# A change to a kernel

A Trainium2 kernel in raw Bass. Each change is traced through the code before it is run; then its result is given, and at the end why.

## The inputs

From the reference program:

~~~python
kernel_name = 'mk_xattn_seq_d4_seqx_r4_3291c4'
~~~

The reference program's inputs, by name, type and shape:

~~~text
x: float32 [16, 128, 256]
ctx_768: float32 [16, 128, 192]
mask_BxS2_if1: int32 [16, 128]
L0_xattn_ln1_g: float32 [256]
L0_xattn_ln1_b: float32 [256]
L0_xattn_a1_Wq: float32 [256, 1024]
L0_xattn_a1_Wk: float32 [256, 1024]
L0_xattn_a1_Wv: float32 [256, 1024]
L0_xattn_a1_Wo: float32 [1024, 256]
L0_xattn_a1_bo: float32 [256]
L0_xattn_ln2_g: float32 [256]
L0_xattn_ln2_b: float32 [256]
L0_xattn_a2_Wq: float32 [256, 1024]
L0_xattn_a2_Wk: float32 [192, 1024]
L0_xattn_a2_Wv: float32 [192, 1024]
L0_xattn_a2_Wo: float32 [1024, 256]
L0_xattn_a2_bo: float32 [256]
L0_xattn_ln3_g: float32 [256]
L0_xattn_ln3_b: float32 [256]
L0_xattn_ff_Wp: float32 [256, 2048]
L0_xattn_ff_bp: float32 [2048]
L0_xattn_ff_Wo: float32 [1024, 256]
L0_xattn_ff_bo: float32 [256]
L1_xattn_Wq: float32 [256, 2048]
L1_xattn_Wk: float32 [192, 2048]
L1_xattn_Wv: float32 [192, 2048]
L1_xattn_Wo: float32 [2048, 256]
L1_xattn_gamma: float32 [256]
L1_xattn_beta: float32 [256]
L2_xattn_Wq: float32 [256, 1024]
L2_xattn_Wk: float32 [192, 1024]
L2_xattn_Wv: float32 [192, 1024]
L2_xattn_Wo: float32 [1024, 256]
L2_xattn_bo: float32 [256]
L2_xattn_gamma: float32 [256]
L2_xattn_beta: float32 [256]
L3_xattn_Wq1: float32 [256, 1024]
L3_xattn_Wk1: float32 [256, 1024]
L3_xattn_Wv1: float32 [256, 1024]
L3_xattn_Wo1: float32 [1024, 256]
L3_xattn_bo1: float32 [256]
L3_xattn_Wq2: float32 [256, 1024]
L3_xattn_Wk2: float32 [192, 1024]
L3_xattn_Wv2: float32 [192, 1024]
L3_xattn_Wo2: float32 [1024, 256]
L3_xattn_bo2: float32 [256]
L3_xattn_Wp: float32 [256, 2048]
L3_xattn_bp: float32 [2048]
L3_xattn_W2: float32 [1024, 256]
L3_xattn_b2: float32 [256]
L3_xattn_g1: float32 [256]
L3_xattn_be1: float32 [256]
L3_xattn_g2: float32 [256]
L3_xattn_be2: float32 [256]
L3_xattn_g3: float32 [256]
L3_xattn_be3: float32 [256]
~~~

## The kernel

This version passes the check below. Parts that the changes do not touch are left out, as marked.

~~~python
from contextlib import ExitStack
import concourse.bass as bass
from concourse import mybir
ALU = mybir.AluOpType
ACT = mybir.ActivationFunctionType
F32 = mybir.dt.float32
F32R = mybir.dt.float32r
I32 = mybir.dt.int32
AX_X = mybir.AxisListType.X
P = 128
B = 16
D = 256
# ... lines 13 to 20 left out
GROUPS = B // 2
GT = 2 * P
# ... lines 23 to 25 left out
CH = 1024
SELF, CROSS, FF, L1 = "self", "cross", "ff", "l1"
KIND = [SELF, CROSS, FF, L1, CROSS, SELF, CROSS, FF]
LAST = len(KIND) - 1
L1PH = KIND.index(L1)
# ... lines 31 to 53 left out
PREP_USES = [4 if k == CROSS and CROSS not in KIND[:n] else 2 for n, k in enumerate(KIND)]
# ... lines 55 to 65 left out
def opens(g):
    return isinstance(g, int) and g == 0
# ... lines 68 to 72 left out
    after = later(ph, g, left, 1)
# ... lines 74 to 79 left out
    after = later(ph, g, left, 2 if opens(g) else 1)
# ... lines 81 to 96 left out
    return (n - (KIND[ph] == FF)) * body_uses(ph, LOOP)
def context_uses(ph):
# ... lines 99 to 105 stand in the diff
for _p in range(LAST + 1):
    G_BASE.append(_n + opening_uses(_p))
    _n = G_BASE[-1] + loop_uses(_p, GROUPS - 2) + body_uses(_p, 1) + body_uses(_p, 0)
# ... lines 109 to 132 left out
def build(nc, t, out):
    with ExitStack() as ctx:
        def sb(name, shape, dt=F32):
            return ctx.enter_context(nc.sbuf_tensor(name, shape, dt))
        def sem(name):
            return ctx.enter_context(nc.semaphore(name))
        X = sb("X", [P, B, D])
        XB = sb("XB", [P, 2, D])
        WAh, WAl = sb("WAh", [P, 6 * CH], F32R), sb("WAl", [P, 6 * CH], F32R)
# ... lines 142 to 145 left out
        hTh, hTl = sb("hTh", [P, 2, GT], F32R), sb("hTl", [P, 2, GT], F32R)
        hTf = sb("hTf", [P, 2, GT])
        cRaw = sb("cRaw", [P, 2, 2 * P])
        cTh, cTl = sb("cTh", [P, 2, GT], F32R), sb("cTl", [P, 2, GT], F32R)
        Z = sb("Z", [P, 2, D])
        Pr = sb("Pr", [P, 4, 4 * P])
        PT = sb("PT", [P, 2, 4 * P])
        ident = sb("ident", [P, P])
# ... lines 154 to 175 left out
        mask_rows = big[:, 24 * GT:24 * GT + B * P].bitcast(I32)
# ... lines 177 to 186 left out
        NA = 12 * P
        psS = [ctx.enter_context(nc.psum_tensor(f"psS{i}", [P, 512], F32)) for i in range(4)]
        psO = [ctx.enter_context(nc.psum_tensor(f"psO{i}", [P, 512], F32)) for i in range(2)]
        psG = [ctx.enter_context(nc.psum_tensor(f"psG{i}", [P, 512], F32)) for i in range(2)]
# ... lines 191 to 196 left out
        first_loaded = [sem(f"first_loaded_{w}") for w in "qkvo"]
        left_loaded, left_rounded, left_split = sem("left_loaded"), sem("left_rounded"), sem("left_split")
# ... lines 199 to 204 stand in the diff
        context_loaded = sem("context_loaded")
        mask_loaded = sem("mask_loaded")
        stored = sem("stored")
# ... lines 208 to 213 stand in the diff
        wa_rounded, wa_split = sem("wa_rounded"), sem("wa_split")
        wb_rounded, wb_split = sem("wb_rounded"), sem("wb_split")
        g_full = sem("g_full")
        m_full, merged = sem("m_full"), sem("merged")
        g_drained = [sem("g_drained0"), sem("g_drained1")]
        ln_step = sem("ln_step")
        z_ready = sem("z_ready")
        x_turned = sem("x_turned")
# ... lines 222 to 250 left out
        def rows_of(ph):
# ... lines 252 to 261 left out
            for n in (1, 2):
                to = raw[:, 2 * n * CH:(2 * n + 2) * CH].rearrange("p (c n) -> p c n", c=2)
# ... lines 264 to 276 left out
            return before(B_CHUNKS, ph) + chunks
        def rounded_due(ph, c):
# ... lines 279 to 284 stand in the diff
        def ahead_due(ph, tiles):
            return 8 * sum(k == FF for k in KIND[:ph]) + tiles
        def o_parts(O, o):
            return O[:, :].rearrange("p (b n) -> p b n", b=2)[:, :, o * GT:(o + 1) * GT]
        def product_parts(W, n):
            h, e = n % H1, n % 2
            ps = psS[n % 4]
            if n < H1:
                to = W[:, 0:2 * NA].rearrange("p (c n) -> p c n", c=2)
# ... lines 294 to 296 left out
            at = 2 * NA + H1 * D + (h // 2) * D
            parts = [(W[:, 2 * NA + h * D:2 * NA + (h + 1) * D], ps[:, 0:D])]
            return parts + [(W[:, at:at + D], ps[:, D:2 * D])] if e else parts
        blocks = [nc.dram_tensor(f"blocks_{w}", (P, 2 * H1, n, 32), F32, kind="Internal").ap()
                  for w, n in (("q", D // 32), ("k", DC // 32), ("v", DC // 32))]
        def weight_turns():
            moves = [(q_turned[n], raw_q1[:, chunk(n)], (raw_loaded, raw_due(L1PH))) for n in range(4)]
            moves += [(k_turned[:, chunk(n)], raw_k1[:, chunk(n)], (raw_loaded, raw_due(L1PH))) for n in range(3)]
            for n in range(3):
                a, b = 2 * DC * V_HEADS[n], 2 * DC * V_HEADS[n + 1]
                to = raw[:, 5 * CH + a:5 * CH + b] if n < 2 else big[:, 0:b - a]
                moves.append((to, raw_v1[:, a:b], (big_loaded, 32)))
            return moves
        WEIGHT_TURNS = 10
# ... lines 311 to 318 stand in the diff
        def chunk(c):
            return slice(c * CH, (c + 1) * CH)
        def half_chunk(c, half):
            return slice(c * CH + half * 512, c * CH + (half + 1) * 512)
        def opened(count):
            return not (isinstance(count, int) and count == 0)
        def groups(eng, body, ph, first=True):
# ... lines 326 to 332 left out
        def _(sp):
# ... lines 334 to 336 left out
            def load_context(ph, g):
                n = context_preps_before(ph, g)
                src = t["ctx_768"][bass.ds(2 * g, 2), :, :].rearrange("b p n -> p b n")
# ... lines 340 to 352 left out
            def body(ph, g, left):
# ... lines 354 to 367 left out
                if ph == LAST:
                    for n in (0, 1) if opens(g) else (g,):
                        sp.wait_ge(merged, merges_before(ph, n) + 2)
# ... lines 371 to 373 left out
            sp.dma_start(X[:, 0:2, :], xs[:, 0:2, :]).then_inc(x_loaded, 16)
            for n, ((to, src), loaded) in enumerate(zip(rows_of(0), first_loaded)):
                if n == 0:
                    sp.dma_start(to[:, :, 0:512], src[:, :, 0:512]).then_inc(left_loaded, 16)
                    to, src = to[:, :, 512:CH], src[:, :, 512:CH]
                sp.dma_start(to, src).then_inc(loaded, 16)
                if n == 1:
                    sp.dma_start(X[:, 2:4, :], xs[:, 2:4, :]).then_inc(x_second_loaded, 16)
            sp.dma_start(X[:, 4:B, :], xs[:, 4:B, :]).then_inc(x_rest_loaded, 16)
# ... lines 383 to 390 stand in the diff
                    fetch_context(1)
                if attends(ph):
                    body(ph, 0, LOOP)
                if ph < LAST and ph + 1 != L1PH + 1:
                    if KIND[ph] != L1:
# ... lines 396 to 402 stand in the diff
                    sp.wait_ge(ahead_lo, ahead_due(ph, 8))
                    sp.dma_start(raw_v1, blocks[2].rearrange("p h j a -> p (h j a)")).then_inc(big_loaded, 16)
                    sp.dma_start(raw_o1, t["L1_xattn_Wo"].rearrange("(c p) n -> p c n", p=P)).then_inc(big_loaded, 16)
# ... lines 406 to 413 stand in the diff
        def _(pool):
            pool.memset(ident[:, :], 0.0).then_inc(ident_ready, 1)
            pool.wait_ge(ident_ready, 1)
            pool.affine_select(out=ident[:, :], in_=ident[:, :], compare_op=ALU.not_equal, fill=1.0, base=0,
# ... lines 418 to 466 left out
        def _(act):
            act.dma_start(norm_cols[:, :, :, :], t["norm_columns"]).then_inc(norms_loaded, 16)
            act.dma_start(hid_cols[:, :, :], t["hidden_bias_columns"]).then_inc(params_loaded, 16)
            act.dma_start(bo_rows[:, :, :], t["bias_rows"].partition_broadcast(P)).then_inc(params_loaded, 16)
            def round_chunk(ph, c):
                to = WAl if stacked(ph, c) else WAh
                act.activation(to[:, chunk(c)], raw[:, chunk(c)], ACT.Copy).then_inc(wa_rounded, 1)
# ... lines 474 to 490 stand in the diff
                ps = psG[k]
                act.wait_ge(g_full, use + 1)
                if KIND[ph] == L1:
                    act.activation(cA[:, b * P:(b + 1) * P], ps[:, 0:P], ACT.Copy).then_inc(c_turned, 1)
                else:
                    if not opens(g):
                        act.wait_ge(context_kept, 32 * g)
                    act.activation(cTh[:, :, b * P:(b + 1) * P], ps[:, 0:GT].rearrange("p (c n) -> p c n", c=2),
# ... lines 499 to 505 stand in the diff
            def exps(ph, g, i, scores):
                qb = quads_before(ph, g)
# ... lines 508 to 523 left out
            def drain_k(u, use):
                act.wait_ge(g_full, use + 1)
                act.activation(K[:, 2 * u:2 * u + 2, :], psG[1][:, :].rearrange("p (f n) -> p f n", f=2),
                               ACT.Copy).then_inc(g_drained[1], 1)
            def drain_v(ph, half, use):
                act.wait_ge(g_full, use + 1)
                act.activation(V[:, 1, half * 512:(half + 1) * 512], psG[1][:, :], ACT.Copy,
                               scale=V_SCALE[ph]).then_inc(g_drained[1], 1)
            def project(ph, use):
                for u in range(4):
# ... lines 534 to 536 left out
                    if ph and u != 1:
# ... lines 538 to 540 left out
                        else:
                            act.wait_ge(g_full, G_BASE[ph] - opening_uses(ph))
# ... lines 543 to 545 left out
                drain_k(1, use + 5)
                if KIND[ph] == CROSS:
                    turn_second(ph)
# ... lines 549 to 561 stand in the diff
                p0 = 12 if proj else 8
                for u in range(2):
                    if proj and opens(g):
                        if u == 0:
                            drain_q(proj[0], 0, ub)
                            round_b(ph, 0)
                            drain_k(0, ub + 1)
                            round_b(ph, 1)
                        else:
                            drain_q(proj[0], 1, ub + 2)
                            drain_k(1, ub + 3)
# ... lines 573 to 602 left out
                if proj:
                    drain_v(proj[0], 0, ub + 9)
# ... lines 605 to 608 left out
                if proj:
                    exps(*proj, 0, psS[0])
                    exps(*proj, 1, psS[1])
                    drain_v(proj[0], 1, ub + 11)
                else:
                    drain_hidden(7, ub + 7)
                order = tail_order(nxt)
# ... lines 616 to 622 stand in the diff
                        exps(*proj, 2 + int(use[1]), psS[2 + int(use[1])])
# ... lines 624 to 629 left out
            def drain_hidden(m, use):
                act.wait_ge(g_full, use + 1)
                act.activation(HT[:, m, :], psG[m % 2][:, :], ACT.Copy).then_inc(g_drained[m % 2], 1)
# ... lines 633 to 641 left out
            def mlp(ph, g, left):
                nxt, ub = prepared(ph, g, left), uses_before(ph, g)
# ... lines 644 to 711 left out
            def drain_turned(ph, g, i):
                act.wait_ge(t_full, quads_before(ph, g) + i + 1)
                act.activation(PT[:, i % 2, :], psS[0][:, :], ACT.Copy).then_inc(pt_ready, 1)
            def drain_t(u, use, k):
                act.wait_ge(g_full, use + 1)
                act.activation(TT[:, 2 * u:2 * u + 2, :], psG[k][:, :].rearrange("p (m n) -> p m n", m=2),
                               ACT.Copy, scale=D1 ** -0.5).then_inc(g_drained[k], 1)
            def round_product(n):
                act.wait_ge(pre_full, n + 1)
                for to, of in product_parts(WAh, n):
                    ins = act.activation(to, of, ACT.Copy)
                ins.then_inc(pre_hi, 1)
            bodies = {SELF: attention, CROSS: attention, FF: mlp, L1: reassociated}
            act.wait_ge(left_loaded, 16)
# ... lines 726 to 732 stand in the diff
            act.wait_ge(first_loaded[1], 16)
            for c in range(2, 4):
                round_chunk(0, c)
            for ph in range(len(KIND)):
                if KIND[ph] == L1:
# ... lines 738 to 741 left out
                    act.activation(cA[:, :].rearrange("p (b n) -> p b n", b=2),
                                   psO[0][:, :].rearrange("p (b n) -> p b n", b=2)[:, :, 0:P], ACT.Copy).then_inc(c_turned, 2)
                    for u in range(6):
# ... lines 745 to 751 stand in the diff
                groups(act, bodies[KIND[ph]], ph)
        @block.vector
        def _(dve):
# ... lines 755 to 784 left out
            def norm_part(ph, g, n):
                done = LN_STEPS * norms_before(ph, g)
                if KIND[ph] == L1:
                    if n == 0:
                        for b in range(2):
                            dve.tensor_copy(Z[:, b:b + 1, :], X[:, bass.ds(2 * g + b, 1), :]).then_inc(z_ready, 1)
                elif n == 0:
                    for b in range(2):
                        dve.bn_stats(stats[:, b, :], X[:, bass.ds(2 * g + b, 1), :].rearrange("p b n -> p (b n)")).then_inc(ln_step, 1)
                elif n < NORM_PARTS - 1:
                    moments_part(ln_step, done + 2, stats, means[:, :], rstd, sa, sc, ve[:, :], n - 1)
                else:
                    dve.wait_ge(ln_step, done + LN_STEPS)
                    for b in range(2):
                        dve.tensor_scalar(Z[:, b:b + 1, :], X[:, bass.ds(2 * g + b, 1), :], means[:, b:b + 1], rstd[:, 3, b:b + 1],
                                          ALU.subtract, ALU.mult).then_inc(z_ready, 1)
# ... lines 801 to 803 left out
            def turn_x_batch(ph, g, b, use, k):
                dve.wait_ge(g_full, use + 1)
                x_low(ph, g, b, psG[k]).then_inc(g_drained[k], 1)
            def turn_second(ph, b):
                dve.wait_ge(second_full, 2 * (ph > 0) + b + 1)
                x_low(ph, 1, b, psO[b]).then_inc(second_split, 1)
            def x_low(ph, g, b, ps):
                r, done = 2 * (GROUPS * ph + g), 4 * norms_before(ph, g)
                cols = slice(b * P, (b + 1) * P)
                dve.wait_ge(x_turned, r + b + 1)
                if KIND[ph] == L1:
                    return dve.tensor_tensor(hTl[:, :, cols], ps[:, 0:GT].rearrange("p (c n) -> p c n", c=2),
                                             hTh[:, :, cols].bitcast(F32), ALU.subtract)
                for c in range(2):
# ... lines 818 to 824 stand in the diff
                dve.wait_ge(g_full, use + 1)
                dve.wait_ge(c_turned, 2 * context_preps_before(ph, g) + b + 1)
                if KIND[ph] == L1:
                    dve.tensor_copy(cB[0:DB, b, 0, :], ps[0:DB, P:2 * P])
                    dve.tensor_copy(cB[DB:P, b, 1, :], ps[DB:P, P:2 * P]).then_inc(g_drained[k], 1)
                else:
                    dve.tensor_tensor(cTl[:, :, cols], ps[:, 0:GT].rearrange("p (c n) -> p c n", c=2),
                                      cTh[:, :, cols].bitcast(F32), ALU.subtract).then_inc(g_drained[k], 1)
            def turn_x(ph, g, first):
                for b in range(2):
                    turn_x_batch(ph, g, b, first[0] + b, (first[1] + b) % 2)
# ... lines 836 to 857 left out
            def reciprocals(ph, g, i):
                dve.wait_ge(exp_done, quads_before(ph, g) + i + 1)
                dve.reciprocal(rsum[:, i % 4, :], esum[:, i % 4, :]).then_inc(rsum_ready, 1)
# ... lines 861 to 867 left out
            def residual(ph, g, b):
                dve.wait_ge(m_full, merges_before(ph, g) + b + 1)
                dve.wait_ge(xb_ready, norms_before(ph, g) + 1)
                dve.tensor_tensor(X[:, bass.ds(2 * g + b, 1), :], psO[b][:, 0:D].unsqueeze(1), XB[:, b:b + 1, :],
                                  ALU.add).then_inc(merged, 1)
# ... lines 873 to 877 left out
            def drain_k(u, use, k=1):
                dve.wait_ge(g_full, use + 1)
                dve.tensor_copy(K[:, 2 * u:2 * u + 2, :], psG[k][:, :].rearrange("p (f n) -> p f n", f=2)).then_inc(g_drained[k], 1)
            def drain_q(ph, u, use):
                dve.wait_ge(g_full, use + 1)
                dve.tensor_scalar(Q[:, 2 * u:2 * u + 2, :], psG[0][:, :].rearrange("p (f n) -> p f n", f=2), Q_SCALE[ph], None,
                                  ALU.mult).then_inc(g_drained[0], 1)
            def drain_v(ph, half, use, b=0):
                dve.wait_ge(g_full, use + 1)
                dve.tensor_scalar(V[:, b, half * 512:(half + 1) * 512], psG[b][:, :], V_SCALE[ph], None,
                                  ALU.mult).then_inc(g_drained[b], 1)
            def project(ph, use):
# ... lines 890 to 927 stand in the diff
                own_writes(ph, g)
                def norms(start, end):
                    for n in range(start, end):
                        norm_part(*nxt, n)
                drain_turned(ph, g, 0)
                drain_turned(ph, g, 1)
                norms(0, 3)
                drain_turned(ph, g, 2)
                norms(3, 6)
                drain_turned(ph, g, 3)
# ... lines 938 to 946 stand in the diff
                    score_maxima(ph, g, i)
                if proj:
                    drain_q(proj[0], 2, ub + 4)
                    reciprocals(ph, g, 4)
                    drain_k(2, ub + 5)
# ... lines 952 to 1018 left out
            def mlp(ph, g, left):
                nxt, ub = prepared(ph, g, left), uses_before(ph, g)
# ... lines 1021 to 1023 left out
                for m in range(8):
# ... lines 1025 to 1029 left out
                    for n in turns_weights(ph, g, m):
                        to, of, (loaded, due) = weight_turns()[n]
                        dve.wait_ge(loaded, due)
# ... lines 1033 to 1050 stand in the diff
                own_writes(ph, g)
                def low_u(i):
                    j, hi, lo = i % 2, U_hi[i // 2], U_lo[i // 2]
                    cols = slice(j * 512, (j + 1) * 512)
                    dve.wait_ge(u_rounded, 4 * g + i + 1)
                    dve.tensor_tensor(lo[:, cols], psO[0][:, :], hi[:, cols].bitcast(F32), ALU.subtract)
                    cols = slice(CH + j * GT, CH + (j + 1) * GT)
# ... lines 1058 to 1060 left out
                def add_stream(b):
# ... lines 1062 to 1065 left out
                    dve.wait_ge(g_full, ub + use + 1)
                    dve.tensor_tensor(R1[:, b:b + 1, :], psG[k][:, 0:D].unsqueeze(1), X[:, bass.ds(2 * g + b, 1), :],
                                      ALU.add).then_inc(g_drained[k], 1)
                    dve.wait_ge(g_drained[k], halves_before(ph, g) + use // 2 + 1)
                    dve.bn_stats(pstats[:, b, :], R1[:, b, :]).then_inc(post_step, 1)
                def norms(start, end):
# ... lines 1072 to 1077 stand in the diff
                            post_part(g - 1, n)
                reciprocals(ph, g, 0)
# ... lines 1080 to 1090 left out
                reciprocals(ph, g, 2)
                last_norm(5, 7)
                low_u(0)
# ... lines 1094 to 1099 stand in the diff
                if left:
                    norms(0, 6)
# ... lines 1102 to 1107 stand in the diff
                    turn_c_batch(ph, g + 1, 0, ub + at("C0"), 1)
                if left == 1:
# ... lines 1110 to 1115 stand in the diff
                    turn_c_batch(ph, g + 1, 1, ub + at("C1"), 0)
                    copy_context(g + 1)
# ... lines 1118 to 1120 left out
            POST_PARTS = 17
            def post_part(g, n):
                done = POST_STEPS * g + 2
                if n < 14:
                    moments_part(post_step, done, pstats, pmeans[:, :], prstd, psa, psc, pve[:, :], n)
                    return
                done = done + MOMENT_STEPS
                if n == 14:
                    dve.wait_ge(post_step, done)
                for b in range(2):
                    if n == 14:
                        dve.tensor_scalar(R2[:, b, :], R1[:, b, :], pmeans[:, b:b + 1], prstd[:, 3, b:b + 1],
                                          ALU.subtract, ALU.mult).then_inc(post_step, 1)
                    elif n == 15:
                        dve.wait_ge(post_step, done + 1 + b)
                        dve.tensor_tensor(R3[:, b, :], R2[:, b, :], bo_rows[:, L1PH, :], ALU.mult).then_inc(post_step, 1)
                    else:
                        dve.wait_ge(post_step, done + 3 + b)
                        dve.tensor_tensor(X[:, bass.ds(2 * g + b, 1), :], R3[:, b:b + 1, :], bo_rows[:, 8:9, :],
                                          ALU.add).then_inc(post_done, 1)
# ... lines 1141 to 1148 left out
            def low_b(ph, c):
                dve.wait_ge(wb_rounded, wb_due(ph, c + 1))
                dve.tensor_tensor(WBl[:, chunk(c)], raw[:, chunk(6 + c)], WBh[:, chunk(c)].bitcast(F32),
                                  ALU.subtract).then_inc(wb_split, 1)
            def low_chunk(ph, c):
                dve.wait_ge(wa_rounded, rounded_due(ph, c))
                if stacked(ph, c):
                    dve.wait_ge(sign_ready, 2)
                    dve.scalar_tensor_tensor(WAh[:, chunk(c)], WAl[:, chunk(c)].bitcast(F32), lower_minus[:, 0:1],
                                             raw[:, chunk(c)], ALU.mult, ALU.add).then_inc(wa_split, 1)
                else:
                    dve.tensor_tensor(WAl[:, chunk(c)], raw[:, chunk(c)], WAh[:, chunk(c)].bitcast(F32),
                                      ALU.subtract).then_inc(wa_split, 1)
# ... lines 1162 to 1166 left out
            def low_half(c, half, rounded, split):
                dve.wait_ge(rounded, c + 1)
                dve.tensor_tensor(WAl[:, half_chunk(c, half)], raw[:, half_chunk(c, half)],
# ... lines 1170 to 1176 stand in the diff
                low_chunk(0, c)
            for ph in range(len(KIND)):
                if KIND[ph] == L1:
# ... lines 1180 to 1185 left out
                    both = psO[0][:, :].rearrange("p (b n) -> p b n", b=2)
                    dve.tensor_copy(cB[0:DB, :, 0, :], both[0:DB, :, P:2 * P])
# ... lines 1188 to 1194 stand in the diff
                        x_low(ph, 1, b, (psS[0], psO[1])[b]).then_inc(second_x_split, 1)
                    mask_scores(0, 0)
                    masked_maxima(0, 0)
                if attends(ph) and opening_uses(ph):
# ... lines 1199 to 1203 left out
        def _(pe):
# ... lines 1205 to 1210 left out
            def turn_x_batch(ph, g, b, k, free):
                free(k)
                pe.wait_ge(z_ready, 2 * (GROUPS * ph + g) + b + 1)
                for c in range(2):
                    ins = pe.transpose(psG[k % 2][:, c * P:(c + 1) * P], Z[:, b, c * P:(c + 1) * P], ident[:, :])
                ins.then_inc(g_full, 1)
# ... lines 1217 to 1223 left out
            def turn_second(ph):
                for b in range(2):
                    pe.wait_ge(z_ready, 2 * (GROUPS * ph + 1) + b + 1)
                    for c in range(2):
                        ins = pe.transpose(psO[b][:, c * P:(c + 1) * P], Z[:, b, c * P:(c + 1) * P], ident[:, :])
                    ins.then_inc(second_full, 1)
            def turn_x(ph, g, first, free):
                for b in range(2):
                    turn_x_batch(ph, g, b, first + b, free)
# ... lines 1233 to 1235 left out
            def turn_probabilities(ph, g, i):
                qb = quads_before(ph, g)
                ps = psS[0 if KIND[ph] == L1 else i % 4]
# ... lines 1239 to 1244 left out
            def project(ph, u, k, free, keys, opening=False):
                context = KIND[ph] == CROSS and keys
                c0 = 2 * keys
                if ph == 0 and not keys and u < 2 and opening:
                    pe.wait_ge(left_split, 2)
                else:
                    pe.wait_ge(wa_split, wa_due(ph, c0 + 2))
                free(k)
                for f in (2 * u, 2 * u + 1):
                    ps = psG[k % 2][:, (f % 2) * GT:(f % 2 + 1) * GT]
                    for c in range(2):
                        cols = slice((c0 + c) * CH + f * P, (c0 + c) * CH + (f + 1) * P)
                        if context and c == 1:
# ... lines 1258 to 1272 stand in the diff
                        pe.matmul(ps, h[:, 1, tok], WAh[:, cols], start=False, stop=False)
                        ins = pe.matmul(ps, l[:, 1, tok], WAh[:, cols], start=False, stop=True)
                    else:
                        ins = three(ps, h[:, c, tok], l[:, c, tok], WAh[:, cols], WAl[:, cols], c == 0, c == 1)
                ins.then_inc(g_full, 1)
            def scores(ph, g, s):
                if ph or s or not opens(g):
                    pe.wait_ge(exp_done, quads_before(ph, g) + 4 * s)
                for j in range(PAIR * s, PAIR * s + PAIR):
                    for b in range(2):
                        tok = slice(b * P, (b + 1) * P)
                        for p in range(2):
                            for e in range(2):
                                rows = slice(e * HD, (e + 1) * HD)
                                at = (2 * b + p) * P
# ... lines 1288 to 1291 left out
            def attention(ph, g, left):
                proj, nxt = projected(ph, g, left), prepared(ph, g, left)
                hb, qb, ob = halves_before(ph, g), quads_before(ph, g), o_before(ph, g)
                p0 = 12 if proj else 8
                def free(k):
                    bank_free(ph, g, k)
# ... lines 1298 to 1342 left out
                if not proj:
# ... lines 1344 to 1346 left out
                    pe.wait_ge(g_drained[1], hb)
# ... lines 1348 to 1356 left out
                    weigh(2)
                    weigh(3)
# ... lines 1359 to 1365 stand in the diff
                    pe.wait_ge(second_split, 2 * (ph > 0) + 2)
                pe.wait_ge(g_drained[1], hb - turned(proj[0]))
# ... lines 1368 to 1388 left out
            def hidden_tile(ps, m):
                for part in range(2):
                    for c in range(2):
                        at = (2 * c + part) * CH + m * P
# ... lines 1393 to 1395 left out
            def mlp(ph, g, left):
                nxt, hb = prepared(ph, g, left), halves_before(ph, g)
                def free(k):
                    bank_free(ph, g, k)
                for k in (0, 1):
                    pe.wait_ge(g_drained[k], hb)
# ... lines 1402 to 1407 left out
                if nxt and not opens(g):
                    turn_x(*nxt, 0, free)
                pe.wait_ge(wb_split, wb_due(ph, B_CHUNKS[ph]))
                if opens(g):
# ... lines 1412 to 1419 stand in the diff
            def down(ph, hi, lo, b, split, done):
                for m in range(8):
# ... lines 1422 to 1426 left out
            def context_scores(g, i, halves=range(2)):
                b, j = i // 2, i % 2
                tok = slice(b * P, (b + 1) * P)
                ps = l1_ps[i % 3]
# ... lines 1431 to 1441 left out
            def reassociated(ph, g, left):
                nxt, hb = prepared(ph, g, left), halves_before(ph, g)
                qb, ob = quads_before(ph, g), o_before(ph, g)
                at = l1_order(left).index
                def free(k):
                    bank_free(ph, g, k)
# ... lines 1448 to 1514 left out
            def products_of_weights():
                def product(n):
                    h, e, ps = n % H1, n % 2, psS[n % 4]
# ... lines 1518 to 1536 left out
                pe.wait_ge(hidden_done, gh_due(L1PH - 1, GROUPS - 1, 8))
                for n in range(2 * H1):
                    if n == H1:
                        pe.wait_ge(big_loaded, 32)
# ... lines 1541 to 1547 stand in the diff
                    products_of_weights()
                    pe.wait_ge(merged, merges_before(ph, 0))
# ... lines 1550 to 1555 left out
                    def free(k):
                        pe.wait_ge(g_drained[k % 2], first + k // 2)
# ... lines 1558 to 1562 left out
                    for b in range(2):
                        pe.wait_ge(z_ready, 2 * (GROUPS * ph + 1) + b + 1)
# ... lines 1565 to 1571 left out
                    pe.wait_ge(g_drained[0], first + 3)
                    context_scores(0, 0)
# ... lines 1574 to 1596 stand in the diff
    import concourse.bacc as bacc
    from concourse.bass_utils import run_bass_kernel_spmd
    laid_out = {name: inputs[name] for name in ["x", "ctx_768", "mask_BxS2_if1"] + [n for ws in WEIGHTS for n in ws]}
# ... lines 1600 to 1615 left out
~~~

## The check

Each version is built for the chip and then run in the instruction-level simulator with its race detector on. The run must end, and the outputs must be finite and agree with the reference within bounds. A version can fail by a data race, a semaphore race, a deadlock, NaN or inf, wrong values, a read of memory that it has not written, or a refusal by the build. The simulator fills memory that was never written with NaN and refuses most reads of bytes that still belong to an earlier tile.

## Change 1, to the kernel above

~~~diff
--- before.py
+++ after.py
@@ -99,7 +99,7 @@
     return 2 * turned(ph)
 def opening_uses(ph):
     if attends(ph) and not (ph and attends(ph - 1)):
-        return 12 - 4 * (ph == L1PH + 1) + context_uses(ph) + (PREP_USES[ph] if ph == 0 else 0)
+        return 12 - 4 * (ph == L1PH + 1) + context_uses(ph)
     return 6 if KIND[ph] == L1 else 0
 G_BASE = []
 _n = 0
@@ -199,6 +199,7 @@
         raw_loaded = sem("raw_loaded")
         big_loaded = sem("big_loaded")
         blocks_kept = sem("blocks_kept")
+        first_mask_loaded = sem("first_mask_loaded")
         weights_turned = sem("weights_turned")
         first_context, first_context_read = sem("first_context"), sem("first_context_read")
         second_x, second_x_split = sem("second_x"), sem("second_x_split")
@@ -208,6 +209,7 @@
         context_kept, context_back = sem("context_kept"), sem("context_back")
         ident_ready = sem("ident_ready")
         sign_ready = sem("sign_ready")
+        first_full, first_split = sem("first_full"), sem("first_split")
         second_full = sem("second_full")
         second_split = sem("second_split")
         cb_zeroed = sem("cb_zeroed")
@@ -279,6 +281,8 @@
             return wa_due(ph, ((0, 1, 3, 2, 4, 5) if ph and attends(ph - 1) else range(6)).index(c) + 1)
         def stacked(ph, c):
             return KIND[ph] == CROSS and c in (3, 5)
+        def x_tiles(ph, g):
+            return (cTh, cTl) if ph == 0 and opens(g) else (hTh, hTl)
         PARAMS = 2
         def gh_due(ph, g, tiles):
             return (GROUPS - 1) * 8 * sum(k == FF for k in KIND[:ph]) + 8 * (g - 1) + tiles
@@ -311,8 +315,8 @@
         def turns_weights(ph, g, m):
             if ph + 1 != L1PH or not isinstance(g, int):
                 return ()
-            return {GROUPS - 2: {1: (0,), 3: (1,), 5: (2,), 7: (3,)},
-                    GROUPS - 1: {1: (4,), 2: (5,), 3: (6,), 4: (7,), 5: (8,), 6: (9,)}}.get(g, {}).get(m, ())
+            return {GROUPS - 2: {6: (0,), 7: (1, 2)},
+                    GROUPS - 1: {m: (m + 3,) for m in range(7)}}.get(g, {}).get(m, ())
         kept_hi = nc.dram_tensor("kept_hi", (GROUPS, P, 2, GT), F32, kind="Internal").ap()
         kept_lo = nc.dram_tensor("kept_lo", (GROUPS, P, 2, GT), F32, kind="Internal").ap()
         block = ctx.enter_context(nc.Block())
@@ -383,8 +387,7 @@
             for to, name in zip(blocks, WEIGHTS[L1PH]):
                 src = t[name].rearrange("(j b) (h i a) -> i b h j a", b=32, i=4, a=32)
                 for i in range(4):
-                    for j in range(to.shape[2]):
-                        sp.dma_start(to[32 * i:32 * i + 32, :, j, :], src[i, :, :, j, :]).then_inc(blocks_kept, 16)
+                    sp.dma_start(to[32 * i:32 * i + 32, :, :, :], src[i, :, :, :, :]).then_inc(blocks_kept, 16)
             for ph in range(len(KIND)):
                 if attends(ph) and ph and not attends(ph - 1):
                     sp.wait_ge(g_full, G_BASE[ph])
@@ -396,7 +399,7 @@
                         sp.wait_ge(wa_split, wa_due(ph, A_CHUNKS[ph]))
                         sp.wait_ge(wb_split, wb_due(ph, B_CHUNKS[ph]))
                     if ph + 1 == L1PH:
-                        sp.wait_ge(blocks_kept, 16 * 4 * sum(to.shape[2] for to in blocks))
+                        sp.wait_ge(blocks_kept, 16 * 4 * len(blocks))
                     load_weights(ph + 1)
                 if ph + 1 == L1PH:
                     sp.wait_ge(m_full, merges_before(ph, 0))
@@ -406,8 +409,10 @@
                 if ph == L1PH:
                     load_context(ph, 0)
                     sp.wait_ge(pre_full, 2 * H1)
+                    row = t["mask_BxS2_if1"].rearrange("b n -> (b n)").partition_broadcast(P)
+                    sp.dma_start(mask_rows[:, 0:GT], row[:, 0:GT]).then_inc(first_mask_loaded, 16)
+                    sp.dma_start(mask_rows[:, GT:B * P], row[:, GT:B * P]).then_inc(mask_loaded, 16)
                     load_weights(ph + 1)
-                    sp.dma_start(mask_rows, t["mask_BxS2_if1"].rearrange("b n -> (b n)").partition_broadcast(P)).then_inc(mask_loaded, 16)
                 groups(sp, body, ph, not attends(ph))
             sp.wait_ge(stored, 16 * GROUPS)
         @block.gpsimd
@@ -474,17 +479,17 @@
             def turn_second(ph):
                 for b in range(2):
                     act.wait_ge(second_full, 2 * (ph > 0) + b + 1)
-                    x_part(ph, b, psO[b])
-            def turn_x_batch(ph, b, use, k):
+                    x_part(ph, 1, b, psO[b])
+            def turn_x_batch(ph, g, b, use, k):
                 act.wait_ge(g_full, use + 1)
-                x_part(ph, b, psG[k])
-            def x_part(ph, b, ps):
+                x_part(ph, g, b, psG[k])
+            def x_part(ph, g, b, ps):
                 if KIND[ph] == L1:
                     act.activation(hTh[:, :, b * P:(b + 1) * P], ps[:, 0:GT].rearrange("p (c n) -> p c n", c=2),
                                    ACT.Copy).then_inc(x_turned, 1)
                     return
                 for c in range(2):
-                    ins = act.activation(hTh[:, c, b * P:(b + 1) * P], ps[:, c * P:(c + 1) * P], ACT.Identity,
+                    ins = act.activation(x_tiles(ph, g)[0][:, c, b * P:(b + 1) * P], ps[:, c * P:(c + 1) * P], ACT.Identity,
                                          scale=norm_cols[:, ph, 0, c:c + 1], bias=norm_cols[:, ph, 1, c:c + 1])
                 ins.then_inc(x_turned, 1)
             def turn_c_batch(ph, g, b, use, k):
@@ -499,7 +504,7 @@
                                    ACT.Copy).then_inc(c_turned, 1)
             def turn_x(ph, g, first):
                 for b in range(2):
-                    turn_x_batch(ph, b, first[0] + b, (first[1] + b) % 2)
+                    turn_x_batch(ph, g, b, first[0] + b, (first[1] + b) % 2)
             def turn_c(ph, g, first):
                 for b in range(2):
                     turn_c_batch(ph, g, b, first[0] + b, (first[1] + b) % 2)
@@ -549,13 +554,13 @@
                 drain_k(3, use + 7)
                 for i in range(3):
                     exps(ph, 0, i, psS[i])
+                    if i == 1 and KIND[ph] != CROSS:
+                        turn_second(ph)
                 if KIND[ph] == CROSS:
                     drain_v(ph, 1, use + 11)
                     exps(ph, 0, 3, psS[3])
                 else:
                     exps(ph, 0, 3, psS[3])
-                    act.wait_ge(g_full, use + 12)
-                    turn_second(ph)
                     drain_v(ph, 1, use + 11)
             def attention(ph, g, left):
                 ub, proj, nxt = uses_before(ph, g), projected(ph, g, left), prepared(ph, g, left)
@@ -616,7 +621,7 @@
                 for use, k in zip(order, ring_places(order)):
                     if use[0] in "XC":
                         if use[0] == "X":
-                            turn_x_batch(nxt[0], int(use[1]), ub + p0 + k, k % 2)
+                            turn_x_batch(*nxt, int(use[1]), ub + p0 + k, k % 2)
                         else:
                             turn_c_batch(*nxt, int(use[1]), ub + p0 + k, k % 2)
                     if proj and use in ("X0", "X1"):
@@ -726,7 +731,9 @@
             for c in range(2):
                 act.activation(WAh[:, half_chunk(c, 0)], raw[:, half_chunk(c, 0)], ACT.Copy).then_inc(left_rounded, 1)
             act.wait_ge(norms_loaded, 16)
-            turn_x(0, 0, (0, 0))
+            for b in range(2):
+                act.wait_ge(first_full, b + 1)
+                x_part(0, 0, b, psO[b])
             act.wait_ge(first_loaded[0], 16)
             for c in range(2):
                 act.activation(WAh[:, half_chunk(c, 1)], raw[:, half_chunk(c, 1)], ACT.Copy).then_inc(wa_rounded, 1)
@@ -745,7 +752,7 @@
                         drain_t(u, G_BASE[ph] - 6 + u, u % 2)
                     for b in range(2):
                         act.wait_ge(second_x, b + 1)
-                        x_part(ph, b, (psS[0], psO[1])[b])
+                        x_part(ph, 1, b, (psS[0], psO[1])[b])
                     exps(ph, 0, 0, l1_ps[0])
                 if attends(ph) and opening_uses(ph):
                     project(ph, G_BASE[ph] - context_uses(ph) - 12)
@@ -818,7 +825,8 @@
                     dve.tensor_scalar(hTf[:, c, cols], ps[:, c * P:(c + 1) * P], norm_cols[:, ph, 0, c:c + 1],
                                       norm_cols[:, ph, 1, c:c + 1], ALU.mult, ALU.add).then_inc(turn_step, 1)
                 dve.wait_ge(turn_step, done + 2 * b + 2)
-                return dve.tensor_tensor(hTl[:, :, cols], hTf[:, :, cols], hTh[:, :, cols].bitcast(F32),
+                hi, lo = x_tiles(ph, g)
+                return dve.tensor_tensor(lo[:, :, cols], hTf[:, :, cols], hi[:, :, cols].bitcast(F32),
                                          ALU.subtract)
             def turn_c_batch(ph, g, b, use, k):
                 ps, cols = psG[k], slice(b * P, (b + 1) * P)
@@ -890,38 +898,38 @@
                 def norms(start, end):
                     for n in range(start, end):
                         norm_part(ph, 1, n)
+                def last_norm(start, end):
+                    if ph:
+                        for n in range(start, end):
+                            post_part(GROUPS - 1, n)
                 if ph == 0:
                     dve.wait_ge(x_second_loaded, 16)
-                norms(0, 5)
-                norms(5, 8)
-                low_chunk(ph, 4)
-                if ph == 0:
+                    norms(0, 8)
+                    low_chunk(ph, 4)
                     low_chunk(ph, 5)
-                drain_k(0, use + 4, 0)
-                if ph:
+                    drain_k(0, use + 4, 0)
+                    norms(8, 12)
+                    drain_k(2, use + 6, 0)
+                    norms(12, NORM_PARTS)
+                else:
+                    drain_k(0, use + 4, 0)
+                    low_chunk(ph, 4)
                     low_chunk(ph, 5)
-                norms(8, 12)
-                drain_k(2, use + 6, 0)
-                norms(12, NORM_PARTS)
+                    drain_k(2, use + 6, 0)
+                last_norm(0, 4)
                 for i in range(4):
                     score_maxima(ph, 0, i)
                 drain_v(ph, 0, use + 8)
                 reciprocals(ph, 0, 0)
                 drain_v(ph, 0, use + 9, 1)
-                if KIND[ph] == CROSS:
-                    turn_second(ph, 0)
-                    reciprocals(ph, 0, 1)
-                    drain_v(ph, 1, use + 10)
-                    turn_second(ph, 1)
-                    reciprocals(ph, 0, 2)
-                    reciprocals(ph, 0, 3)
-                else:
-                    reciprocals(ph, 0, 1)
-                    drain_v(ph, 1, use + 10)
-                    reciprocals(ph, 0, 2)
-                    reciprocals(ph, 0, 3)
-                    turn_second(ph, 0)
-                    turn_second(ph, 1)
+                last_norm(4, 8)
+                turn_second(ph, 0)
+                reciprocals(ph, 0, 1)
+                drain_v(ph, 1, use + 10)
+                turn_second(ph, 1)
+                reciprocals(ph, 0, 2)
+                last_norm(8, 11)
+                reciprocals(ph, 0, 3)
             def attention(ph, g, left):
                 ub, proj, nxt = uses_before(ph, g), projected(ph, g, left), prepared(ph, g, left)
                 p0 = 12 if proj else 8
@@ -938,9 +946,10 @@
                 if left == 0 and attends(ph + 1):
                     low_chunk(ph + 1, 4)
                 if ph == L1PH + 1 and opens(g):
-                    for n in range(POST_PARTS):
+                    for n in range(11, POST_PARTS):
                         post_part(GROUPS - 1, n)
-                        norms(6 + n, min(7 + n, NORM_PARTS))
+                        norms(n - 5, n - 4)
+                    norms(12, NORM_PARTS)
                 else:
                     norms(6, NORM_PARTS)
                 for i in range(4, 8):
@@ -1033,18 +1042,19 @@
                         if n:
                             dve.wait_ge(weights_turned, n)
                         dve.transpose(to, of).then_inc(weights_turned, 1)
-                    if opens(g) and m in (3, 4):
-                        low_b(ph, m - 3)
-                    first, each = (5, 6) if opens(g) else (0, 3)
-                    if nxt and m >= first:
-                        for n in range(each * (m - first), min(each * (m - first + 1), NORM_PARTS)):
+                    if opens(g) and m in (2, 3):
+                        low_b(ph, m - 2)
+                    parts = (0, 0, 2, 2, 2, 6, 10, 14, 16) if opens(g) else (0, 3, 6, 9, 12, 15, 16, 16, 16)
+                    if nxt:
+                        for n in range(parts[m], parts[m + 1]):
                             norm_part(*nxt, n)
                 if opens(g):
                     residual(ph, 0, 0)
+                    residual(ph, 0, 1)
                 if nxt:
                     turn_x(*nxt, (ub, 0))
-                for n, b in ((0, 1), (1, 0), (1, 1)) if opens(g) else ((g, 0), (g, 1)):
-                    residual(ph, n, b)
+                for b in range(2):
+                    residual(ph, 1 if opens(g) else g, b)
             def reassociated(ph, g, left):
                 nxt, ub, qb = prepared(ph, g, left), uses_before(ph, g), quads_before(ph, g)
                 at = l1_order(left).index
@@ -1072,6 +1082,9 @@
                     if nxt:
                         for n in range(start, end):
                             norm_part(*nxt, n)
+                def second_norms(start, end):
+                    for n in range(start, end):
+                        norm_part(ph + 1, 1, n)
                 def last_norm(start, end):
                     for n in range(start, end):
                         if not opens(g):
@@ -1094,6 +1107,8 @@
                 last_norm(7, 9)
                 reciprocals(ph, g, 3)
                 if left:
+                    if opens(g):
+                        dve.wait_ge(mask_loaded, 16)
                     write_mask(g + 1)
                 low_u(1)
                 last_norm(9, POST_PARTS)
@@ -1102,6 +1117,8 @@
                 low_u(2)
                 if left:
                     norms(6, 16)
+                else:
+                    second_norms(0, 9)
                 add_stream(0)
                 low_u(3)
                 if left:
@@ -1110,6 +1127,7 @@
                     low_chunk(ph + 1, 0)
                 if left == 0:
                     low_chunk(ph + 1, 2)
+                    second_norms(9, NORM_PARTS)
                     low_chunk(ph + 1, 3)
                 add_stream(1)
                 if left:
@@ -1170,7 +1188,9 @@
                                   WAh[:, half_chunk(c, half)].bitcast(F32), ALU.subtract).then_inc(split, 1)
             for c in range(2):
                 low_half(c, 0, left_rounded, left_split)
-            turn_x(0, 0, (0, 0))
+            for b in range(2):
+                dve.wait_ge(first_full, b + 1)
+                x_low(0, 0, b, psO[b]).then_inc(first_split, 1)
             for c in range(2):
                 low_half(c, 1, wa_rounded, wa_split)
             for c in range(2, 4):
@@ -1188,7 +1208,7 @@
                     dve.tensor_copy(cB[DB:P, :, 1, :], both[DB:P, :, P:2 * P]).then_inc(first_context_read, 1)
                     copy_context(0)
                     normalise_tokens(ph, 1)
-                    dve.wait_ge(mask_loaded, 16)
+                    dve.wait_ge(first_mask_loaded, 16)
                     write_mask(0)
                     for b in range(2):
                         dve.wait_ge(second_x, b + 1)
@@ -1258,15 +1278,34 @@
                             pe.matmul(ps, WAh[:, cols], cTh[:, 1, :], start=False, stop=False)
                             ins = pe.matmul(ps, WAh[:, cols], cTl[:, 1, :], start=False, stop=True)
                         else:
-                            h, l = (cTh, cTl) if context else (hTh, hTl)
+                            h, l = (cTh, cTl) if context or (ph == 0 and opening) else (hTh, hTl)
                             ins = three(ps, WAh[:, cols], WAl[:, cols], h[:, c, :], l[:, c, :], c == 0, c == 1)
                 ins.then_inc(g_full, 1)
-            def values(ph, b, half, k, free):
+            def first_project():
+                def pass_of(k, f, w, x, start=False, stop=False):
+                    for c in range(2):
+                        at = c * CH + (2 * k + f) * P
+                        ins = pe.matmul(psG[k][:, f * GT:(f + 1) * GT], w[:, at:at + P], x[:, c, :],
+                                        start=start and c == 0, stop=stop and c == 1)
+                    return ins
+                pe.wait_ge(left_rounded, 2)
+                pe.wait_ge(x_turned, 2)
+                for k in range(2):
+                    pass_of(k, 0, WAh, cTh, start=True)
+                    pe.wait_ge(left_split, 2)
+                    pass_of(k, 0, WAl, cTh)
+                pe.wait_ge(first_split, 2)
+                for k in range(2):
+                    pass_of(k, 0, WAh, cTl, stop=True)
+                    pass_of(k, 1, WAh, cTh, start=True)
+                    pass_of(k, 1, WAl, cTh)
+                    pass_of(k, 1, WAh, cTl, stop=True).then_inc(g_full, 1)
+            def values(ph, b, half, k, free, opening=False):
                 cross = KIND[ph] == CROSS
                 ps, tok = psG[k % 2][:, :], slice(b * P, (b + 1) * P)
                 pe.wait_ge(wa_split, wa_due(ph, 6))
                 free(k)
-                h, l = (cTh, cTl) if cross else (hTh, hTl)
+                h, l = (cTh, cTl) if cross or (ph == 0 and opening) else (hTh, hTl)
                 for c in range(2):
                     cols = slice((4 + c) * CH + half * 512, (4 + c) * CH + (half + 1) * 512)
                     if cross and c == 1:
@@ -1359,7 +1398,7 @@
                     hidden_piece(7)
                     tail()
                     return
-                late = ph == L1PH + 1 and opens(g)
+                late = opens(g) and opening_uses(ph)
                 for i in range(2 if late else 4):
                     turn_probabilities(ph, g, i)
                 if opens(g) and opening_uses(ph):
@@ -1412,8 +1451,7 @@
                     pe.wait_ge(merged, merges_before(ph, 0))
                     for b in range(2):
                         down(ph, Ah, Al, b, ahead_lo, ahead_due(ph, 0))
-                        if b == 0:
-                            turn_x(*nxt, 0, free)
+                    turn_x(*nxt, 0, free)
                 for b in range(2):
                     pe.wait_ge(merged, merges_before(ph, h) + b - 1)
                     down(ph, Oh, Ol, b, gl_done, gh_due(ph, h, 0))
@@ -1541,7 +1579,11 @@
                     product(n)
             bodies = {SELF: attention, CROSS: attention, FF: mlp, L1: reassociated}
             pe.wait_ge(ident_ready, 2)
-            turn_x(0, 0, 0, lambda k: None)
+            for b in range(2):
+                pe.wait_ge(z_ready, b + 1)
+                for c in range(2):
+                    ins = pe.transpose(psO[b][:, c * P:(c + 1) * P], Z[:, b, c * P:(c + 1) * P], ident[:, :])
+                ins.then_inc(first_full, 1)
             for ph in range(len(KIND)):
                 if KIND[ph] == L1:
                     first = (G_BASE[ph] - opening_uses(ph)) // 2
@@ -1574,23 +1616,21 @@
                 if attends(ph) and opening_uses(ph):
                     first = (G_BASE[ph] - context_uses(ph) - 12) // 2
                     def free(k):
-                        pe.wait_ge(g_drained[k % 2], first + k // 2)
+                        if first + k // 2:
+                            pe.wait_ge(g_drained[k % 2], first + k // 2)
                     if ph == 0:
-                        free(1)
-                    for k in range(4 if ph == L1PH + 1 else 0, 7):
+                        first_project()
+                    for k in range(4 if ph == L1PH + 1 else 2 * (ph == 0), 7):
                         if k == 4 and reloaded(ph):
                             pe.wait_ge(context_back, 32 * (reloads_before(ph, 0) + 1))
                         project(ph, k % 4, k, free, k >= 4, True)
                     for k in range(2):
                         pe.wait_ge(g_drained[k], first + 3)
                     scores(ph, 0, 0)
-                    if KIND[ph] == CROSS:
-                        turn_second(ph)
-                    project(ph, 3, 7, free, True)
-                    if KIND[ph] != CROSS:
-                        turn_second(ph)
+                    turn_second(ph)
+                    project(ph, 3, 7, free, True, True)
                     for k in range(8, 12):
-                        values(ph, k % 2, (k - 8) // 2, k, free)
+                        values(ph, k % 2, (k - 8) // 2, k, free, True)
                 groups(pe, bodies[KIND[ph]], ph)
 def kernel(**inputs):
     import numpy as np
~~~

### Trace

1. Hunks in order.
 - `opening_uses` drops `PREP_USES[0]`.
 - New semaphores `first_mask_loaded`, `first_full`, `first_split`; new `x_tiles`, giving `cTh/cTl` for phase 0 group 0.
 - `turns_weights` is rescheduled.
 - SP: the `blocks` copies lose the `j` loop, with the matching wait; the mask load is split in two and moved before `load_weights`.
 - ACT: `x_part` gains `g`; `turn_second` moves between exps 1 and 2; the start reads `psO[b]`.
 - DVE: `x_low` uses `x_tiles`; `project` is reordered; post parts are spread out; mlp norm parts and residuals move; `second_norms` is added in L1's last group; the mask waits and the start change.
 - PE: `first_project`, `values(..., opening)`, `late`, mlp `turn_x` after both `down` calls, start transposes into `psO`, guarded `free`, `turn_second` before projection 7.

2. Use counts. KIND[0] is SELF, so `PREP_USES[0]` is 2 and phase 0 opened with 14 uses. The two prep uses went to `turn_x(0, 0, (0, 0))`. Both they and their `g_drained` increments are gone, replaced by `first_full` and `first_split`. Now G_BASE[0] = 12 and `use` = 0. `first_project` increments `g_full` twice (uses 0 and 1), k = 2..6 give five, k = 7 one, k = 8..11 four: 12 in total. PE's `first` = 0. For k = 2, `free` waits `g_drained[0] >= 1`, the drain of use 0. For k = 3 it waits `g_drained[1] >= 1`. The counts agree.

3. Start in `psO`. PE waits `z_ready >= b + 1`, transposes into `psO[b]` and increments `first_full`. ACT waits `first_full`, writes `cTh` and increments `x_turned` to 1, then 2. DVE waits `x_turned, r + b + 1` with r = 0, so it reads the same bank only after ACT finishes. It writes `cTl` and increments `first_split`. Does the later `turn_second` overwrite `psO` while DVE reads it? `first_project` waits `first_split >= 2` before PE gets there. That closes it; ACT's reads are covered through `x_turned`.

4. `first_project` operands. `at` = c*1024 + (2k+f)*128, at most column 511 of each chunk, is exactly `half_chunk(c, 0)`. WAh is covered by `left_rounded >= 2`, WAl by `left_split >= 2`, `cTh` by `x_turned >= 2`, `cTl` by `first_split >= 2`. Does the second half's start flag destroy the first half's sum? The Trainium skill (PSUM) says the first-matmul flag clears written bits across the whole bank, on the quadrants that the matmul writes, without clearing data. In bank k the f = 0 sequence is WAh*cTh with start, WAl*cTh, then WAh*cTl with stop, all before the f = 1 start. Nothing is added to f = 0 afterwards. The interleaved k = 1 group sits in another bank. The sums survive, and `g_full` rides on the last matmul of each bank.

5. Readers of the group 0 tiles. Projections k = 2..6 pass `opening=True`, k = 7 passes `True, True`, and `values` passes `True`; for phase 0 all select `cTh, cTl`. `turn_second` calls `x_part(ph, 1, ...)`; `opens(1)` is false, so `hTh/hTl` receive group 1. Projection 7 and the values therefore do not read overwritten tiles. `attention` passes no opening flag and reads `hTh`, which holds group 1. Nothing on PE reads `hTh` before that.

6. Deadlock in phase 0 opening.
 - DVE: norms 0..7, chunks 4 and 5, drain use 4, norms 8..11, drain use 6, norms 12..15, maxima, drain use 8, drain use 9, `turn_second(0)`, drain use 10, `turn_second(1)`.
 - PE: k = 2..6, scores, `turn_second`, k = 7, values 8..11.
 PE's `turn_second` wants `z_ready` of group 1, which follows drain use 6, already produced. Scores are issued before it, so the four maxima can proceed. ACT drains use 7, does exps 0 and 1, then waits `second_full`, which PE signals before k = 7. Is ACT's drain of use 7 before that a cycle? PE's `turn_second` needs only DVE's norms, so PE reaches k = 7; `free(7)` wants three drains of bank 1 (uses 1, 3, 5). No cycle. Value 9 wants four, including use 7; value 10 wants DVE's use 8; value 11 wants use 9. DVE's `turn_second(0)` wants `x_turned >= 3`, given by ACT after exps 1. All are met.

7. Release of `psO` into attention. PE waits `second_split, 2 * (ph > 0) + 2`, which is 2 for phase 0 and 4 for phase 4. DVE makes two increments per opening. `late` now covers phase 0 too: two probability turns, then that wait. DVE drains turns 0 and 1 first, with no need of the later two. The remaining late turns stand in omitted lines.

8. Phase 4 opening. Only phases 0 and 4 call `project`, so `if ph` means phase 4. Post parts 0..3, 4..7 and 8..10 run there, and 11..16 in attention: 17 in all, in order. The accompanying norms run `n - 5` = 6..11, then 12..15, following 0..5. Nothing is skipped or repeated.

9. `second_norms`. `norms(6, 16)` and 14 moment parts give NORM_PARTS = 16. Parts 0..8 and 9..15 of (4, 1) run in L1's last group. That norm used to run in phase 4's `project`, so it is moved, not doubled. Does its Z write hit an unread Z of (4, 0)? L1's own norms run only under `if left`, so (4, 0) was normalised by group 6. The statistics are separate from `pstats`. X of group 1 was posted in body 2; five bodies lie between, but the wait that orders this read after it is in omitted lines. No printed conflict.

10. Mask. The first DMA covers columns 0..255, read by `write_mask(0)` after `first_mask_loaded >= 16`. The other covers 256..2047, and DVE waits `mask_loaded >= 16` in group 0 before `write_mask(1)`. Each semaphore has one DMA, so neither wait can be met by the other. Both follow `pre_full >= 16`. Whether `load_weights` held a wait that also protected this region is omitted.

11. Weight turns. Group 6: m = 6 gives 0, m = 7 gives 1 and 2. Group 7: m = 0..6 gives 3..9. All ten, in order, each no earlier than before; turns 7..9 keep m = 4, 5, 6 and `big_loaded >= 32`.

12. mlp. Opening parts are 1:0-1, 4:2-5, 5:6-9, 6:10-13, 7:14-15; the others are 0..15 by threes. All 16 are covered. PE does both `down` calls, then `turn_x`; DVE does residuals (0,0) and (0,1), then `turn_x`. The orders match, and the next `down` needs `merged` base+1. `low_b` comes one tile earlier; ACT's `round_b` place there is omitted.

13. `blocks` copies. Three tensors times four copies is 12, and the wait is 16*4*3 = 192. From the four 1024-column chunks of q, 2*H1 = 16. One q copy is 32*16*8 = 4096 runs of 32 floats, about 256 per engine, far below the skill's 65,535. As written, the source has four dimensions, b, h, j and a, where it had three. Is that form refused? The Trainium skill gives no dimension limit for a plain DMA, and no printed line settles it.

14. Nothing printed fails. The riskiest new access is DVE and PE sharing `psO[b]` at the start, closed by `pe.wait_ge(first_split, 2)`. The largest remaining doubt is a build refusal of the four-dimensional DRAM copy, then the omitted waits of steps 9, 10 and 12. A pass is forecast, with reserve.

Verdict before the run: it passes the check (chance of passing: 62 in 100).

### Result

The version passed the check. It also gave the right result on a Trainium2 chip.

## Why change 1 passed

A near version failed with a semaphore race:

~~~text
SemaphoreRace: DVE (I-5867) waits for semaphore $121 mask_loaded >= 16, which can be met by SP (I-235) (incremented it to 16) and also by SP (I-236) (incremented it to 32): on hardware the wait may pass after either.
~~~

From that version to this one (the hunks that bear on the fault; 4 others are left out):

~~~diff
--- before.py
+++ after.py
@@ -200,4 +200,5 @@
         big_loaded = sem("big_loaded")
         blocks_kept = sem("blocks_kept")
+        first_mask_loaded = sem("first_mask_loaded")
         weights_turned = sem("weights_turned")
         first_context, first_context_read = sem("first_context"), sem("first_context_read")
@@ -411,5 +411,5 @@
                     sp.wait_ge(pre_full, 2 * H1)
                     row = t["mask_BxS2_if1"].rearrange("b n -> (b n)").partition_broadcast(P)
-                    sp.dma_start(mask_rows[:, 0:GT], row[:, 0:GT]).then_inc(mask_loaded, 16)
+                    sp.dma_start(mask_rows[:, 0:GT], row[:, 0:GT]).then_inc(first_mask_loaded, 16)
                     sp.dma_start(mask_rows[:, GT:B * P], row[:, GT:B * P]).then_inc(mask_loaded, 16)
                     load_weights(ph + 1)
@@ -1109,5 +1109,5 @@
                 if left:
                     if opens(g):
-                        dve.wait_ge(mask_loaded, 32)
+                        dve.wait_ge(mask_loaded, 16)
                     write_mask(g + 1)
                 low_u(1)
@@ -1209,5 +1209,5 @@
                     copy_context(0)
                     normalise_tokens(ph, 1)
-                    dve.wait_ge(mask_loaded, 16)
+                    dve.wait_ge(first_mask_loaded, 16)
                     write_mask(0)
                     for b in range(2):
~~~

The easiest place to break was the split mask load. SP issues `mask_rows[:, 0:GT]` and `mask_rows[:, GT:B * P]` one after the other, with no wait between them.

In the near version both incremented `mask_loaded`, and DVE's `dve.wait_ge(mask_loaded, 16)` stood before `write_mask(0)`. The message names DVE (I-5867), with SP (I-235) raising the semaphore to 16 and SP (I-236) to 32. The Trainium skill (DMA) gives the mechanism. A DMA finishes on up to 16 engines separately, and another DMA's early completions can fill the count of a shared semaphore. A count of 16 therefore did not prove that the first columns had landed.

Here the first load ends in `.then_inc(first_mask_loaded, 16)` and DVE waits `first_mask_loaded, 16`. The rest alone raises `mask_loaded`, awaited at 16 under `if opens(g)` before `write_mask(g + 1)`. Each wait needs the full count of its only DMA.

The new opening holds too. `pe.wait_ge(first_split, 2)` keeps PE from reusing `psO` and from reading `cTl` too soon. The first half of each `psG` bank gets its last matmul before the second half starts.

The trace in hindsight. The forecast was right. Step 10 decided it: one DMA per mask semaphore, each awaited at its full 16. Steps 3, 4 and 6 close the new opening.

Step 9 is false in "five bodies lie between": group 1 is posted in body 2 and `second_norms` runs in body 7, so bodies 3 to 6, four, lie between. Step 9 also answers its question about unread Z only with who wrote it, naming no line that orders PE's read.

The pass settles step 13's doubt about the four-dimensional copy. It also answers, for this program, the omitted waits of steps 9, 10 and 12. Steps 5 and 7 rest partly on left-out attention lines.

To carry over. When one DMA is split so that a consumer can start on the first part, check that the early wait is on a semaphore raised by that part alone, or that every other increment of it is ordered after the wait or after that part's increment; with two unordered DMAs on one semaphore, the first 16 does not prove that the first has landed.
